# A change to a kernel

A Trainium2 kernel in raw Bass. Each change is traced through the code before it is run; then its result is given, and at the end why.

## The inputs

From the reference program:

~~~python
kernel_name = 'mk_gnn_preln_d4_gnn_r32_7e2ba3'
~~~

The reference program's inputs, by name, type and shape:

~~~text
x: float32 [3125, 128]
src: int32 [100000]
dst: int32 [100000]
edge_attr_16: float32 [100000, 16]
L0_gnn_Wl: float32 [128, 128]
L0_gnn_bl: float32 [128]
L0_gnn_Wr: float32 [128, 128]
L0_gnn_br: float32 [128]
L1_gnn_W: float32 [128, 128]
L1_gnn_a: float32 [4, 80]
L2_gnn_Ws: float32 [5, 128, 128]
L2_gnn_bs: float32 [5, 128]
L3_gnn_W: float32 [128, 128]
L3_gnn_b: float32 [128]
~~~

## The kernel

This version passes the check below. Parts that the changes do not touch are left out, as marked.

~~~python
import concourse.bass as bass
# ... lines 2 to 10 stand in the diff
NODES = 3125
EDGES = 100000
D = 128
TILES = -(-NODES // P)
PAD_NODES = P * TILES
STEPS = -(-EDGES // P)
PAD_EDGES = P * STEPS
HEADS, HEAD_D, EDGE_F = 4, 32, 16
ROUNDS = 5
RING = 2
K = 17
# ... lines 22 to 27 stand in the diff
SPARE = PAD_EDGES + 1
SCAN_ROWS = SPARE + P
WIDE = D + HEADS
PAYLOAD = 2 + HEADS
GROUP = 4
STEP_GROUPS = [(a, min(GROUP, K - a)) for a in range(0, K, GROUP)]
# ... lines 34 to 36 left out
P_SAGE, P_ATT, P_MAX, P_GCN_S, P_GCN_D = 0, 1, 2, 2 + ROUNDS, 3 + ROUNDS
J_L, J_R, J_WH, J_CONV, J_GCN = 0, 1, 2, 3, 3 + ROUNDS
class Steps:
    def __init__(self, eng, sem):
        self.eng, self.sem, self.n, self.at, self.outer = eng, sem, 0, None, []
    def __call__(self, ins):
        self.begin(ins)
        self.wait()
    def begin(self, ins):
        ins.then_inc(self.sem, 1)
        self.n += 1
    def wait(self):
        self.eng.wait_ge(self.sem, self.value())
    def value(self):
        return self.n if self.at is None else self.at + self.n
    def enter(self, turn, per):
        self.outer.append((self.n, self.at, per))
        self.at, self.n = turn * per + self.value(), 0
    def leave(self, turns):
        n, at, per = self.outer.pop()
        assert self.n == per, (self.n, per)
        self.n, self.at = n + per * turns, at
def build(nc, x, src, dst, edge_attr, Wl, Wr, W1, W2T, W3T, bl, br, b2, b3, att, out):
    es = ExitStack()
    with es:
        def sb(name, shape, dt=F32):
            return es.enter_context(nc.sbuf_tensor(name, shape, dt))
        def sem(name):
            return es.enter_context(nc.semaphore(name))
        table = nc.dram_tensor("table", (PAD_NODES, D), F32).ap()
        wide_table = nc.dram_tensor("wide_table", (PAD_NODES, WIDE), F32).ap()
        src_term_table = nc.dram_tensor("src_term_table", (PAD_NODES, HEADS), F32).ap()
# ... lines 69 to 74 stand in the diff
        H = sb("H", [P, TILES, D])
        R = sb("R", [P, TILES, D])
        U = sb("U", [P, TILES, D])
        V = sb("V", [P, TILES, D])
        src_i = sb("src_i", [P, STEPS], I32)
        dst_i = sb("dst_i", [P, STEPS], I32)
# ... lines 81 to 110 stand in the diff
        iota = sb("iota", [P, P])
        row = sb("row", [P, 1])
        ident = sb("ident", [P, P])
        ident_b = sb("ident_b", [P, P], F16)
# ... lines 115 to 121 stand in the diff
        attr_products = gathered[1][:].rearrange("p k w -> p (k w)")[:, 0:K * HEADS * EDGE_F]\
            .rearrange("p (k h f) -> p k h f", k=K, h=HEADS)
        degree = [sb("degree_s", [P, TILES]), sb("degree_d", [P, TILES])]
# ... lines 125 to 130 left out
        spare_row = sb("spare_row", [P, TILES])
# ... lines 132 to 144 left out
        state = sb("state", [P, D])
        joined_T = sb("joined_T", [P, P + 1])
        fix_rows = sb("fix_rows", [P, D])
        logit = sb("logit", [P, K, HEADS])
# ... lines 149 to 151 left out
        dst_term = sb("dst_term", [P, TILES, HEADS])
        src_term = sb("src_term", [P, TILES, HEADS])
        w_l, w_r, w_1, w_3 = (sb(n, [P, D]) for n in ("w_l", "w_r", "w_1", "w_3"))
        w_2 = sb("w_2", [P, ROUNDS, D])
        bias_l, bias_r, bias_3 = (sb(n, [P, D]) for n in ("bias_l", "bias_r", "bias_3"))
        bias_2 = sb("bias_2", [P, ROUNDS, D])
        att_w = sb("att_w", [P, HEADS, 2 * HEAD_D + EDGE_F])
        bank = [es.enter_context(nc.psum_tensor(f"bank{b}", [P, 512], F32)) for b in range(8)]
        delta_ps = bank[0][:, 0:TILES * (K + 1)].rearrange("p (t k) -> p t k", k=K + 1)
# ... lines 161 to 173 stand in the diff
        weights_loaded = sem("weights_loaded")
        vec = sem("vec")
        constants_made = sem("constants_made")
        zeros_made = sem("zeros_made")
        zeros_stored = sem("zeros_stored")
        count_hot_made = sem("count_hot_made")
        count_hot_used = sem("count_hot_used")
        counted = sem("counted")
# ... lines 182 to 205 left out
        rows_free = sem("rows_free")
        index_copied = sem("index_copied")
        gathering = sem("gathering")
        rows_gathered = [sem(f"rows_gathered{s}") for s in range(RING)]
        chunk_scanned = sem("chunk_scanned")
        running_stored = sem("running_stored")
        scan_slot_free = sem("scan_slot_free")
        logits_shifted = sem("logits_shifted")
        exps_made = sem("exps_made")
# ... lines 215 to 233 left out
        src_terms_ready = sem("src_terms_ready")
        src_terms_stored = sem("src_terms_stored")
# ... lines 236 to 241 stand in the diff
        gelu_made = sem("gelu_made")
        out_ready = sem("out_ready")
        out_stored = sem("out_stored")
# ... lines 245 to 250 stand in the diff
            sp.dma_start(src_i[:], per_edge(src)).then_inc(edges_loaded, 16)
            sp.dma_start(dst_i[:], per_edge(dst)).then_inc(edges_loaded, 16)
            sp.wait_ge(zeros_made, 1)
            with nc.allow_non_contiguous_dma(reason="one word of each partition"):
                sp.dma_start(key_before_i[1:P, :], per_edge(dst)[0:P - 1, STEPS - 1:STEPS]).then_inc(edges_loaded, 16)
            sp.dma_start(X[:], by_node(x)).then_inc(x_loaded, 16)
            for tile, a in ((w_l[:], Wl), (w_r[:], Wr), (w_1[:], W1), (w_3[:], W3T),
# ... lines 258 to 263 left out
                sp.dma_start(tile, a).then_inc(weights_loaded, 16)
            sp.dma_start(src_term_at_start[0:PAD_EDGES, :].rearrange("(p s) h -> p (s h)", s=STEPS),
                         terms[:].rearrange("p s h -> p (s h)")).then_inc(zeros_stored, 16)
            for r in running:
                sp.dma_start(r[ZERO_ROW:ZERO_ROW + 1, :], terms[0:1, 0:D // HEADS, :].rearrange("p s h -> p (s h)"))\
                    .then_inc(zeros_stored, 16)
                sp.dma_start(r[SPARE:SCAN_ROWS, :], terms[:, 0:D // HEADS, :].rearrange("p s h -> p (s h)"))\
                    .then_inc(zeros_stored, 16)
            sp.sem_inc(payload_free, RING)
            with sp.Fori(0, LOOPS) as i:
                for s in range(RING):
                    sp.wait_ge(scattered[s], (i + 1) * (16 * K))
                    sp.sem_inc(payload_free, 1)
            sorted_pk = payload_sorted.rearrange("(p s) c -> p s c", s=STEPS)
# ... lines 278 to 283 stand in the diff
                    sp.dma_start(by_node(end_table[order]), end[order][:].unsqueeze(2)).then_inc(ends_stored, 16)
            store_ends(0)
            def store_table(groups_before, rows):
                for g, (a, m) in enumerate(TILE_GROUPS):
                    sp.wait_ge(table_ready, groups_before + g + 1)
                    sp.dma_start(by_node(table)[:, a:a + m, :], rows[:, a:a + m, :]).then_inc(table_stored, 16)
            def store_running(pass_no, order):
                with sp.Fori(0, LOOPS) as i:
                    for s in range(RING):
                        n = i * RING + s + pass_no * CHUNKS
                        sp.wait_ge(chunk_scanned, n + 1)
                        sp.dma_start(running_pk[order][:, bass.ds((i * RING + s) * (K * D), K * D)],
                                     scanned[s][:].rearrange("p k d -> p (k d)")).then_inc(running_stored, 16)
# ... lines 297 to 302 stand in the diff
            with nc.allow_non_contiguous_dma(reason="four words of each node"):
                sp.dma_start(by_node(src_term_table), src_term[:]).then_inc(src_terms_stored, 16)
# ... lines 305 to 310 stand in the diff
                .then_inc(src_terms_loaded, 16)
            store_running(P_ATT, 0)
            store_table(NTG, U)
            with sp.Fori(0, ROUNDS - 1) as r:
                store_running(r + P_MAX, 1)
                store_table((r + 2) * NTG, U)
# ... lines 317 to 320 left out
            sp.wait_ge(out_ready, 1)
            sp.dma_start(by_node(out), X[:]).then_inc(out_stored, 16)
            sp.wait_ge(out_stored, 16)
            sp.wait_ge(zeros_stored, 16 * 5)
            sp.wait_ge(table_stored, 16 * NTG * (ROUNDS + 2))
        @block.gpsimd
        def _(pool):
            pool.iota(iota_i[:], pattern=[[1, P]], base=0, channel_multiplier=0).then_inc(iota_made, 1)
            pool.iota(row_i[:], pattern=[[0, 1]], base=0, channel_multiplier=1).then_inc(iota_made, 1)
            def gather(out_, table_, index, done):
                pool.indirect_dma_start(out=out_, out_offset=None, in_=table_,
                                        in_offset=bass.IndirectOffsetOnAxis(ap=index, axis=0)).then_inc(done, 16)
            def scatter(table_, index, rows, done):
                pool.indirect_dma_start(out=table_, out_offset=bass.IndirectOffsetOnAxis(ap=index, axis=0),
                                        in_=rows, in_offset=None).then_inc(done, 16)
# ... lines 336 to 342 left out
            def read_first_ends(order):
                pool.wait_ge(ends_stored, 16 * (order + 1))
                pool.wait_ge(key0_made, order + 1)
                gather(end_of_first[order][:], end_table[order], key0_i[order][:], first_ends_read)
            def gather_edges(pass_no, order, table_, width):
                with pool.Fori(0, LOOPS) as i:
                    for s in range(RING):
                        n = i * RING + s + pass_no * CHUNKS
                        pool.wait_ge(rows_free, n + 1)
# ... lines 352 to 360 stand in the diff
                gather(fix_rows[:], running[order], fix_row[order][:], fix_read)
                pool.wait_ge(fix_made, pass_no + 1)
                pool.sem_inc(gathering, 1)
                scatter(running[order], fix_row[order][:], fix_rows[:], fix_written)
                pool.wait_ge(fix_written, (pass_no + 1) * 16)
# ... lines 366 to 369 left out
            pool.wait_ge(zeros_stored, 16 * 5)
# ... lines 371 to 389 left out
            gather_edges(P_MAX + ROUNDS - 1, 1, table, D)
            read_nodes(P_MAX + ROUNDS - 1, 1)
            pool.wait_ge(table_stored, 16 * NTG * (ROUNDS + 2))
            gather_edges(P_GCN_S, 0, table, D)
            read_nodes(P_GCN_S, 0)
            gather_edges(P_GCN_D, 1, table, D)
# ... lines 396 to 415 stand in the diff
            offsets(1)
            pe.sem_inc(group_placed, RING)
            with pe.Fori(0, LOOPS) as i:
                for s in range(RING):
# ... lines 420 to 422 left out
                    for k in range(K):
                        last = nc.tensor.matmul(delta_ps[:, :, k + 1], hi_hot[s][:, k, :], lo_hot[s][:, k, :],
                                                start=True, stop=True)
                    last.then_inc(deltas_made, 1)
                    for g in range(NSG + 2):
                        if g < NSG:
# ... lines 429 to 431 left out
                            for j in range(m):
                                last = nc.tensor.transpose(hot_T_ps[r][:, j, :], hi_hot[s][:, a + j, :], ident_b[:])
                            last.then_inc(hot_T_made, 1)
                        if 1 <= g <= NSG:
# ... lines 436 to 439 left out
                            for j in range(m):
                                last = nc.tensor.matmul(same_ps[r][:, j, :], hi_hot_T[r][:, j, :], hi_hot_T[r][:, j, :],
                                                        start=True, stop=True)
                            last.then_inc(same_made, 1)
                        if g >= 2:
# ... lines 445 to 450 left out
                            for j in range(m):
                                for part in range(2):
                                    nc.tensor.matmul(place_ps[:, a + j, :], hi_hot_T[r][:, j, :],
                                                     place_parts[s][:, part, :, a + j], start=part == 0, stop=False)
                                last = nc.tensor.matmul(place_ps[:, a + j, :], same_hi[r][:, j, :],
                                                        lo_hot[s][:, a + j, :], start=False, stop=True)
                            last.then_inc(group_placed, 1)
# ... lines 458 to 463 stand in the diff
                    a, m = TILE_GROUPS[g]
                    ready(g)
                    if not (isinstance(job, int) and job == 0 and g < RING):
                        pe.wait_ge(tiles_T_copied, job * NTG + max(g - RING + 1, 0))
                    for j in range(m):
                        last = nc.tensor.transpose(hT_ps[g % RING][:, j, :], tiles[:, a + j, :], ident[:])
                    last.then_inc(tiles_T_made, 1)
                def products(g):
# ... lines 472 to 475 left out
                    for j in range(m):
                        last = nc.tensor.matmul(prod_ps[g % RING][:, j, :], hT[g % RING][:, j, :], weight,
                                                start=True, stop=True)
                    last.then_inc(product_made, 1)
# ... lines 480 to 484 left out
            def join(pass_no):
                pe.wait_ge(state_ready, pass_no + 1)
                nc.tensor.transpose(state_T_ps, state[:], ident[:]).then_inc(state_T_made, 1)
                pe.wait_ge(joined_T_made, pass_no + 1)
                nc.tensor.transpose(joined_ps, joined_T[:, 0:P], ident[:]).then_inc(joined_made, 1)
# ... lines 490 to 510 stand in the diff
            act.wait_ge(constants_made, 1)
            act.sem_inc(hot_T_copied, RING)
            with act.Fori(0, LOOPS) as i:
# ... lines 514 to 525 left out
            def transposed(job, g):
# ... lines 527 to 530 left out
                nc.scalar.activation(hT[g % RING][:, 0:m, :], hT_ps[g % RING][:, 0:m, :], ACT.Copy)\
                    .then_inc(tiles_T_copied, 1)
            def product(job):
                for g in range(NTG):
                    transposed(job, g)
# ... lines 536 to 555 stand in the diff
                        act.wait_ge(nodes_read[g], r * (16 * m) + 16 * m * (P_MAX + 1))
# ... lines 557 to 563 stand in the diff
            nc.scalar.activation(U[:], U[:], ACT.Gelu).then_inc(gelu_made, 1)
        @block.vector
        def _(dve):
            v = nc.vector
            step = Steps(dve, vec)
            tiles = lambda a: a[:].unsqueeze(2).broadcast_to([P, TILES, D])
            step(v.memset(terms[:], 0.0))
            step(v.memset(key_before_i[:], -1))
            dve.sem_inc(zeros_made, 1)
            step(v.memset(key_before_f[:], -1.0))
# ... lines 574 to 580 stand in the diff
            dve.wait_ge(iota_made, 2)
            step(v.tensor_copy(iota[:], iota_i[:]))
            step(v.tensor_copy(row[:], row_i[:]))
            step(v.tensor_scalar(ident[:], iota[:], row[:], None, ALU.is_equal))
            step(v.tensor_scalar(ident_b[:], iota[:], row[:], None, ALU.is_equal))
            step(v.tensor_scalar(later[:], iota[:], row[:], None, ALU.is_gt))
# ... lines 587 to 595 left out
            def one_hot(hot, width, value, n):
                return v.tensor_tensor(hot, iota[:, 0:width].unsqueeze(1).broadcast_to([P, K, width]),
                                       value[:, chunk(n)].unsqueeze(2).broadcast_to([P, K, width]), ALU.is_equal)
            with dve.Fori(0, LOOPS) as i:
                for s in range(RING):
                    n = i * RING + s
# ... lines 602 to 611 stand in the diff
                dve.wait_ge(offsets_made, order + 1)
                step(v.tensor_copy(tmp_2[:], offset_ps))
                step(v.tensor_scalar(end[order][:], end[order][:], tmp_2[:], None, ALU.add))
                step(v.tensor_tensor(start[order][:], end[order][:], degree[order][:], ALU.subtract))
                step(v.tensor_scalar(has_edges[order][:], degree[order][:], 0.0, None, ALU.is_gt))
                step(v.tensor_scalar(tmp_t[:], end[order][:], -1.0 - ZERO_ROW, None, ALU.add))
# ... lines 618 to 623 stand in the diff
            step(v.tensor_tensor(tmp_t[:], start[0][:], spare_row[:], ALU.subtract))
            step(v.tensor_tensor(tmp_t[:], tmp_t[:], has_edges[0][:], ALU.mult))
            step(v.tensor_tensor(start_row[:], tmp_t[:], spare_row[:], ALU.add))
            step(v.tensor_scalar(place_next[:], start[0][:], -float(HALF), None, ALU.add))
            dve.wait_ge(weights_loaded, 160)
            def all_hots(s, n):
                one_hot(hi_hot[s], P, src_hi, n)
                one_hot(lo_hot[s], TILES, src_lo, n).then_inc(hot_made, 1)
# ... lines 632 to 685 left out
            def read_product(job, add):
                for g, (a, m) in enumerate(TILE_GROUPS):
                    dve.wait_ge(product_made, job * NTG + g + 1)
                    to, got = U[:, a:a + m, :], prod_ps[g % RING][:, 0:m, :]
# ... lines 690 to 697 left out
            bias = lambda b: (lambda a, m: b.unsqueeze(1).broadcast_to([P, m, D]))
            dve.wait_ge(x_loaded, 16)
# ... lines 700 to 705 stand in the diff
                step(v.tensor_copy(key0_i[order][:], key[:, 0:1]))
            def fixes(order):
                dve.wait_ge(first_ends_read, 16 * (order + 1))
                step(v.tensor_scalar(tmp_1[:], row[:], float(STEPS), float(STEPS), ALU.mult, ALU.add))
# ... lines 710 to 725 left out
            step(v.tensor_copy(dst_i[:], sorted_sb[:, :, 0]))
            dve.sem_inc(rows_free, RING)
# ... lines 728 to 741 stand in the diff
                dve.sem_inc(logits_shifted, 1)
                dve.wait_ge(exps_made, n + 1)
                step(v.tensor_reduce(top[:], logit[:], AX.X, ALU.add))
# ... lines 745 to 751 stand in the diff
                one_hot(dhi_hot[s], P, dst_hi, m)
# ... lines 753 to 782 stand in the diff
                across = unbroken[order] if op == ALU.add else unbroken_limit
                step(v.tensor_tensor_scan(joined_T[:, 1:], across[:], state_T_ps, neutral, reset, op))
                dve.sem_inc(joined_T_made, 1)
                dve.wait_ge(joined_made, pass_no + 1)
                dve.wait_ge(fix_read, (pass_no + 1) * 16)
                step(v.tensor_tensor(fix_rows[:], fix_rows[:], joined_ps, op))
                dve.sem_inc(fix_made, 1)
# ... lines 790 to 796 stand in the diff
            step(v.tensor_tensor(R[:], R[:], tiles(tmp_t), ALU.mult))
            dve.sem_inc(product_input, 1)
            drained(read_product(J_R, lambda a, m: U[:, a:a + m, :]))
            product_done(J_R)
            step(v.tensor_scalar(U[:], U[:], 0.0, None, ALU.max))
            step(v.tensor_tensor(V[:], U[:], U[:], ALU.mult))
# ... lines 803 to 813 left out
            for term, a0 in ((dst_term, HEAD_D), (src_term, 0)):
# ... lines 815 to 818 left out
                step(v.tensor_reduce(term[:], V[:].rearrange("p t (h e) -> p t h e", h=HEADS), AX.X, ALU.add))
# ... lines 820 to 823 left out
            runs(1, tmp_1[:])
# ... lines 825 to 830 stand in the diff
                step(v.tensor_tensor_scan(terms[:, :, h], cont[0][:], terms[:, :, h], 0.0, ALU.mult, ALU.add))
            step(v.tensor_tensor(terms[:], terms[:], sorted_sb[:, :, 2:PAYLOAD], ALU.add))
            scan_edges(P_ATT, 0, ALU.add, cont[0], attention)
            nodes(P_ATT)
            step(v.tensor_scalar(V[:], R[:], 0.0, None, ALU.min))
            dve.sem_inc(elu_input, 1)
            dve.wait_ge(elu_exp, 1)
            step(v.tensor_scalar(V[:], V[:], -1.0, None, ALU.add))
            step(v.scalar_tensor_tensor(out=R[:], in0=R[:], scalar=0.0, in1=V[:], op0=ALU.max, op1=ALU.add))
            step(v.tensor_tensor(X[:], X[:], R[:], ALU.add))
            normalise(4)
            dve.sem_inc(product_input, 1)
# ... lines 843 to 864 stand in the diff
            step(v.tensor_tensor(stat[:], degree[0][:], degree[1][:], ALU.add))
# ... lines 866 to 906 left out
~~~

## The check

Each version is built for the chip and then run in the instruction-level simulator with its race detector on. The run must end, and the outputs must be finite and agree with the reference within bounds. A version can fail by a data race, a semaphore race, a deadlock, NaN or inf, wrong values, a read of memory that it has not written, or a refusal by the build. The simulator fills memory that was never written with NaN and refuses most reads of bytes that still belong to an earlier tile.

## Change 1, to the kernel above

~~~diff
--- before.py
+++ after.py
@@ -2,9 +2,12 @@
 from concourse import mybir
 from concourse.alu_op_type import AluOpType as ALU
 from contextlib import ExitStack
+import numpy as np
 F32 = mybir.dt.float32
 F16 = mybir.dt.float16
+BF16 = mybir.dt.bfloat16
 I32 = mybir.dt.int32
+I16 = mybir.dt.int16
 ACT = mybir.ActivationFunctionType
 AX = mybir.AxisListType
 P = 128
@@ -22,6 +25,13 @@
 CHUNKS = STEPS // K
 LOOPS = CHUNKS // RING
 assert K * CHUNKS == STEPS and LOOPS * RING == CHUNKS
+KP = 3
+KG = K - KP
+PARTS = 3
+HOT_TILES = 5
+HOT_GROUPS = TILES // HOT_TILES
+assert HOT_TILES * HOT_GROUPS == TILES
+FETCHED = CHUNKS * KP
 BIG = 3.4028234e38
 HALF = PAD_EDGES // 2
 ZERO_ROW = PAD_EDGES
@@ -69,6 +79,7 @@
         end_table = [nc.dram_tensor(f"end_table_{o}", (PAD_NODES, 1), F32).ap() for o in "sd"]
         payload_sorted = nc.dram_tensor("payload_sorted", (PAD_EDGES, PAYLOAD), F32).ap()
         src_term_at_start = nc.dram_tensor("src_term_at_start", (PAD_EDGES + PAD_NODES, HEADS), F32).ap()
+        fetched_ids = [nc.dram_tensor(f"fetched_ids_{o}", (FETCHED, P), I16).ap() for o in "sd"]
         running = [nc.dram_tensor(f"running_{o}", (SCAN_ROWS, D), F32).ap() for o in "sd"]
         running_pk = [r[0:PAD_EDGES, :].rearrange("(p s) d -> p (s d)", s=STEPS) for r in running]
         X = sb("X", [P, TILES, D])
@@ -81,30 +92,50 @@
         ids = [dst_i, src_i]
         key = sb("key", [P, STEPS])
         dst_f = sb("dst_f", [P, STEPS])
-        src_hi = sb("src_hi", [P, STEPS + K])
-        src_lo = sb("src_lo", [P, STEPS + K])
-        dst_hi = sb("dst_hi", [P, STEPS + K])
-        dst_lo = sb("dst_lo", [P, STEPS + K])
         cont = [sb("cont_s", [P, STEPS]), sb("cont_d", [P, STEPS])]
         limit = sb("limit", [P, STEPS])
         sorted_sb = sb("sorted_sb", [P, STEPS, PAYLOAD])
         terms = sb("terms", [P, STEPS, HEADS])
+        dst_hi, dst_lo = (terms[:].rearrange("p s h -> p (s h)")[:, h * STEPS:(h + 1) * STEPS] for h in range(2))
+        def carver(tile):
+            at = [0]
+            def take(shape, dt=F32):
+                words = -(-int(np.prod(shape)) * mybir.dt.size(dt) // 4)
+                view = tile[:, at[0]:at[0] + words].bitcast(dt)[:, 0:int(np.prod(shape))]
+                at[0] += words
+                names = "abcd"[:len(shape)]
+                return view.rearrange(f"p ({' '.join(names)}) -> p {' '.join(names)}",
+                                      **dict(zip(names, shape))) if len(shape) > 1 else view
+            return take
+        region = sb("region", [P, 6200])
+        take = carver(region[:])
+        src_hi = take([STEPS + K])
+        src_lo = take([STEPS + K])
+        lo_hot = [take([K, TILES], F16) for s in range(RING)]
+        place_tables = [take([TILES, K + 1]) for s in range(RING)]
+        place_parts = [take([2, TILES, K + 1], F16) for s in range(RING)]
+        not_first = take([TILES, K + 1])
+        hi_hot_T = [take([GROUP, P], F16) for s in range(RING)]
+        same_hi = [take([GROUP, P], F16) for s in range(RING)]
+        attr = [take([K, EDGE_F]) for s in range(RING)]
+        payload = [take([K, PAYLOAD]) for s in range(RING)]
+        take = carver(region[:])
+        parts = take([TILES, PARTS, WIDE], BF16)
+        fetched = take([KP, PARTS * WIDE])
+        node_hot = [sb(f"node_hot{s}", [P, HOT_TILES, KP * P], BF16) for s in range(RING)]
+        ids_row = [sb(f"ids_row{s}", [P, KP * P], I16) for s in range(RING)]
+        id_columns = sb("id_columns", [P, FETCHED])
+        id_rows = sb("id_rows", [P, P], I16)
+        node_id = sb("node_id", [P, TILES])
         gathered = [sb(f"gathered{s}", [P, K, WIDE]) for s in range(RING)]
         scanned = [sb(f"scanned{s}", [P, K, D]) for s in range(RING)]
         index_ring = [sb(f"index_ring{s}", [P, K], I32) for s in range(RING)]
         hi_hot = [scanned[s][:].rearrange("p k d -> p (k d)").bitcast(F16)[:, 0:K * P]
                   .rearrange("p (k n) -> p k n", k=K) for s in range(RING)]
-        lo_hot = [sb(f"lo_hot{s}", [P, K, TILES], F16)[:] for s in range(RING)]
         in_r = R[:].rearrange("p t d -> p (t d)").bitcast(F16)
         dhi_hot = [in_r[:, s * K * P:(s + 1) * K * P].rearrange("p (k n) -> p k n", k=K) for s in range(RING)]
         dlo_hot = [in_r[:, RING * K * P + s * K * TILES:RING * K * P + (s + 1) * K * TILES]
                    .rearrange("p (k n) -> p k n", k=K) for s in range(RING)]
-        place_tables = [sb(f"place_tables{s}", [P, TILES, K + 1]) for s in range(RING)]
-        place_parts = [sb(f"place_parts{s}", [P, 2, TILES, K + 1], F16) for s in range(RING)]
-        hi_hot_T = [sb(f"hi_hot_T{s}", [P, GROUP, P], F16) for s in range(RING)]
-        same_hi = [sb(f"same_hi{s}", [P, GROUP, P], F16) for s in range(RING)]
-        attr = [sb(f"attr{s}", [P, K, EDGE_F]) for s in range(RING)]
-        payload = [sb(f"payload{s}", [P, K, PAYLOAD]) for s in range(RING)]
         hT = [sb(f"hT{s}", [P, GROUP, P]) for s in range(RING)]
         iota_i = sb("iota_i", [P, P], I32)
         row_i = sb("row_i", [P, 1], I32)
@@ -115,7 +146,6 @@
         later = sb("later", [P, P])
         ones = sb("ones", [P, P])
         zeros_b = sb("zeros_b", [P, P], F16)
-        not_first = sb("not_first", [P, TILES, K + 1])
         place_next = sb("place_next", [P, TILES])
         place_products = gathered[0][:].rearrange("p k w -> p (k w)")[:, 0:K * TILES]\
             .rearrange("p (k t) -> p k t", k=K)
@@ -161,13 +191,15 @@
         place_ps = bank[1][:, 0:K * TILES].rearrange("p (k t) -> p k t", k=K)
         same_ps = [bank[3 + s][:, :].rearrange("p (j e) -> p j e", j=GROUP) for s in range(RING)]
         hot_T_ps = [bank[b][:, 0:256].bitcast(F16).rearrange("p (j e) -> p j e", j=GROUP) for b in (2, 5)]
-        count_ps = [bank[6][:, 0:TILES], bank[7][:, 0:TILES]]
-        offset_ps = bank[6][:, 32:33]
+        count_ps = [bank[6][:, 0:TILES], bank[0][:, 0:TILES]]
+        offset_ps = bank[4][:, 0:1]
         hT_ps = [bank[s][:, :].rearrange("p (j n) -> p j n", j=GROUP) for s in range(RING)]
         prod_ps = [bank[2 + s][:, :].rearrange("p (j o) -> p j o", j=GROUP) for s in range(RING)]
         state_T_ps = bank[4][:, 0:P]
-        joined_ps = bank[5][:, 0:P]
-        unbroken_ps = bank[6][:, 0:P]
+        joined_ps = bank[4][:, 0:P]
+        unbroken_ps = bank[4][:, 0:P]
+        id_rows_ps = bank[4][:, 0:P]
+        fetched_ps = [bank[5 + j] for j in range(KP)]
         iota_made = sem("iota_made")
         edges_loaded = sem("edges_loaded")
         x_loaded = sem("x_loaded")
@@ -236,6 +268,16 @@
         src_terms_scattered = sem("src_terms_scattered")
         src_terms_loaded = sem("src_terms_loaded")
         first_terms_read = sem("first_terms_read")
+        id_columns_made = sem("id_columns_made")
+        id_rows_T_made = sem("id_rows_T_made")
+        id_rows_made = sem("id_rows_made")
+        ids_stored = sem("ids_stored")
+        parts_ready = sem("parts_ready")
+        ids_loaded = [sem(f"ids_loaded{s}") for s in range(RING)]
+        node_hot_made = sem("node_hot_made")
+        node_hot_used = sem("node_hot_used")
+        fetched_copied = sem("fetched_copied")
+        fetched_summed = sem("fetched_summed")
         elu_input = sem("elu_input")
         elu_exp = sem("elu_exp")
         gelu_input = sem("gelu_input")
@@ -245,6 +287,7 @@
         block = es.enter_context(nc.Block())
         by_node = lambda t: t.rearrange("(p t) d -> p t d", t=TILES)
         chunk = lambda n: bass.ds(n * K, K)
+        ID_SPANS = [(a, min(P, FETCHED - a)) for a in range(0, FETCHED, P)]
         @block.sync
         def _(sp):
             per_edge = lambda a: a.rearrange("(p s) -> p s", s=STEPS)
@@ -278,6 +321,10 @@
             sp.dma_start(sorted_sb[:], sorted_pk).then_inc(sorted_loaded, 16)
             with nc.allow_non_contiguous_dma(reason="one word of each partition"):
                 sp.dma_start(key_before_f[1:P, :], sorted_pk[0:P - 1, STEPS - 1, 1:2]).then_inc(sorted_loaded, 16)
+            def store_ids(order):
+                for c, (a, m) in enumerate(ID_SPANS):
+                    sp.wait_ge(id_rows_made, order * len(ID_SPANS) + c + 1)
+                    sp.dma_start(fetched_ids[order][a:a + m, :], id_rows[0:m, :]).then_inc(ids_stored, 16)
             def store_ends(order):
                 sp.wait_ge(ends_made, order + 1)
                 with nc.allow_non_contiguous_dma(reason="a word of each node"):
@@ -297,6 +344,7 @@
                         sp.wait_ge(running_stored, (n + 1) * 16)
                         sp.sem_inc(scan_slot_free, 1)
             sp.sem_inc(scan_slot_free, RING)
+            store_ids(0)
             store_table(0, H)
             store_running(P_SAGE, 0)
             sp.wait_ge(src_terms_ready, 1)
@@ -305,6 +353,7 @@
                 sp.dma_start(by_node(wide_table)[:, :, 0:D], U[:]).then_inc(wide_stored, 16)
                 sp.dma_start(by_node(wide_table)[:, :, D:WIDE], dst_term[:]).then_inc(wide_stored, 16)
             store_ends(1)
+            store_ids(1)
             sp.wait_ge(src_terms_scattered, 16 * TILES)
             sp.dma_start(terms[:].rearrange("p s h -> p (s h)"),
                          src_term_at_start[0:PAD_EDGES, :].rearrange("(p s) h -> p (s h)", s=STEPS))\
@@ -352,9 +401,8 @@
                         pool.tensor_copy(index_ring[s][:], ids[order][:, chunk(i * RING + s)]).then_inc(index_copied, 1)
                         pool.wait_ge(index_copied, n + 1)
                         pool.sem_inc(gathering, 1)
-                        for k in range(K):
-                            to = gathered[s][:].rearrange("p k w -> p (k w)")[:, k * width:(k + 1) * width]
-                            gather(to, table_, index_ring[s][:, k:k + 1], rows_gathered[s])
+                        for k in range(KG):
+                            gather(gathered[s][:, k, 0:width], table_, index_ring[s][:, k:k + 1], rows_gathered[s])
             def read_nodes(pass_no, order):
                 pool.wait_ge(scan_slot_free, (pass_no + 1) * CHUNKS + RING)
                 pool.sem_inc(gathering, 1)
@@ -396,20 +444,23 @@
             read_nodes(P_GCN_D, 1)
         @block.tensor
         def _(pe):
-            def count(order, his, los):
+            def count_begin(order):
                 nc.tensor.matmul(count_ps[order], zeros_b[:], zeros_b[:, 0:TILES], start=True, stop=False)
-                with pe.Fori(0, LOOPS) as i:
-                    for s in range(RING):
-                        pe.wait_ge(count_hot_made, i * RING + s + 1 + order * CHUNKS)
-                        for k in range(K):
-                            last = nc.tensor.matmul(count_ps[order], his[s][:, k, :], los[s][:, k, :],
-                                                    start=False, stop=False)
-                        last.then_inc(count_hot_used, 1)
+            def count_chunk(order, m, s, his, los):
+                pe.wait_ge(count_hot_made, m + 1 + order * CHUNKS)
+                for k in range(K):
+                    last = nc.tensor.matmul(count_ps[order], his[s][:, k, :], los[s][:, k, :], start=False, stop=False)
+                last.then_inc(count_hot_used, 1)
+            def count_end(order):
                 nc.tensor.matmul(count_ps[order], zeros_b[:], zeros_b[:, 0:TILES], start=False, stop=True)\
                     .then_inc(counted, 1)
             pe.wait_ge(constants_made, 1)
             pe.sem_inc(count_hot_used, RING)
-            count(0, hi_hot, lo_hot)
+            count_begin(0)
+            with pe.Fori(0, LOOPS) as i:
+                for s in range(RING):
+                    count_chunk(0, i * RING + s, s, hi_hot, lo_hot)
+            count_end(0)
             def offsets(n):
                 pe.wait_ge(totals_made, n)
                 nc.tensor.matmul(offset_ps, later[:], tmp_1[:], start=True, stop=True).then_inc(offsets_made, 1)
@@ -458,6 +509,30 @@
             def spread_unbroken(order):
                 pe.wait_ge(diag_made, order + 1)
                 nc.tensor.matmul(unbroken_ps, ones[:], diag[:], start=True, stop=True).then_inc(unbroken_read, 1)
+            def transpose_ids(order):
+                for c, (a, m) in enumerate(ID_SPANS):
+                    pe.wait_ge(id_columns_made, order * len(ID_SPANS) + c + 1)
+                    nc.tensor.transpose(id_rows_ps[0:m, :], id_columns[:, a:a + m], ident[:]).then_inc(id_rows_T_made, 1)
+            def fetch(pass_no, width, beside=None):
+                with pe.Fori(0, LOOPS) as i:
+                    pe.wait_ge(parts_ready, pass_no + 1)
+                    for s in range(RING):
+                        n = i * RING + s + pass_no * CHUNKS
+                        pe.wait_ge(fetched_copied, n + 1)
+                        for g in range(HOT_GROUPS):
+                            r = (s * HOT_GROUPS + g) % RING
+                            pe.wait_ge(node_hot_made, n * HOT_GROUPS + g + 1)
+                            for b in range(HOT_TILES):
+                                t = g * HOT_TILES + b
+                                for j in range(KP):
+                                    last = nc.tensor.matmul(fetched_ps[j][:, 0:PARTS * width],
+                                                            node_hot[r][:, b, j * P:(j + 1) * P], parts[:, t, :, 0:width],
+                                                            start=t == 0, stop=t == TILES - 1)
+                            last.then_inc(node_hot_used, 1)
+                        if beside:
+                            beside(i * RING + s, s)
+            pe.sem_inc(node_hot_used, RING)
+            transpose_ids(0)
             spread_unbroken(0)
             def product(job, tiles, weight, ready):
                 def transposes(g):
@@ -490,21 +565,26 @@
             inputs = lambda n: (lambda g: pe.wait_ge(product_input, n) if g == 0 else None)
             pe.wait_ge(weights_loaded, 160)
             product(J_L, H, w_l[:], inputs(1))
-            count(1, dhi_hot, dlo_hot)
+            count_begin(1)
+            fetch(P_SAGE, D, lambda m, s: count_chunk(1, m, s, dhi_hot, dlo_hot))
+            count_end(1)
             join(P_SAGE)
             product(J_R, R, w_r[:], inputs(2))
             product(J_WH, H, w_1[:], inputs(3))
             offsets(2)
+            transpose_ids(1)
             spread_unbroken(1)
+            fetch(P_ATT, WIDE)
             join(P_ATT)
             product(J_CONV, H, w_2[:, 0, :], inputs(4))
             with pe.Fori(0, ROUNDS - 1) as r:
+                fetch(r + P_MAX, D)
                 join(r + P_MAX)
                 product(r + J_CONV + 1, R, w_2[:, bass.ds(r + 1, 1), :].rearrange("p a o -> p (a o)"),
                         lambda g: pe.wait_ge(silu_made, r * NTG + g + 1))
-            join(P_MAX + ROUNDS - 1)
-            join(P_GCN_S)
-            join(P_GCN_D)
+            for pass_no in (P_MAX + ROUNDS - 1, P_GCN_S, P_GCN_D):
+                fetch(pass_no, D)
+                join(pass_no)
             product(J_GCN, R, w_3[:], inputs(5))
         @block.scalar
         def _(act):
@@ -536,20 +616,47 @@
             def root(n):
                 act.wait_ge(squares_summed, n)
                 nc.scalar.activation(stat2[:], stat[:], ACT.Sqrt).then_inc(roots_made, 1)
+            def load_ids(pass_no, order, m, s):
+                act.dma_start(ids_row[s][:], fetched_ids[order].rearrange("(a c) p -> a (c p)", a=1)
+                              [:, bass.ds(m * (KP * P), KP * P)].broadcast_to([P, KP * P])).then_inc(ids_loaded[s], 16)
+            def copy_fetched(pass_no, order, width, attend=False):
+                act.wait_ge(ids_stored, 16 * len(ID_SPANS) * (order + 1))
+                for s in range(RING):
+                    load_ids(pass_no, order, s, s)
+                def body(i, s, ahead):
+                    m = i * RING + s
+                    n = m + pass_no * CHUNKS
+                    act.wait_ge(node_hot_used, n * HOT_GROUPS + HOT_GROUPS + RING)
+                    act.wait_ge(fetched_summed, n + 1)
+                    for j in range(KP):
+                        last = nc.scalar.activation(fetched[:, j, 0:PARTS * width], fetched_ps[j][:, 0:PARTS * width],
+                                                    ACT.Copy)
+                    last.then_inc(fetched_copied, 1)
+                    if ahead:
+                        load_ids(pass_no, order, m + RING, s)
+                    if attend:
+                        act.wait_ge(logits_shifted, m + 1)
+                        nc.scalar.activation(logit[:], logit[:], ACT.Exp).then_inc(exps_made, 1)
+                with act.Fori(0, LOOPS - 1) as i:
+                    for s in range(RING):
+                        body(i, s, True)
+                for s in range(RING):
+                    body(LOOPS - 1, s, False)
+            act.sem_inc(fetched_copied, 1)
             root(1)
             product(J_L)
+            copy_fetched(P_SAGE, 0, D)
             product(J_R)
             root(2)
             root(3)
             product(J_WH)
-            with act.Fori(0, CHUNKS) as i:
-                act.wait_ge(logits_shifted, i + 1)
-                nc.scalar.activation(logit[:], logit[:], ACT.Exp).then_inc(exps_made, 1)
+            copy_fetched(P_ATT, 0, WIDE, attend=True)
             act.wait_ge(elu_input, 1)
             nc.scalar.activation(V[:], V[:], ACT.Exp).then_inc(elu_exp, 1)
             root(4)
             product(J_CONV)
             with act.Fori(0, ROUNDS - 1) as r:
+                copy_fetched(r + P_MAX, 1, D)
                 for g in range(NTG + 1):
                     if g < NTG:
                         a, m = TILE_GROUPS[g]
@@ -557,7 +664,10 @@
                         nc.scalar.activation(R[:, a:a + m, :], R[:, a:a + m, :], ACT.Silu).then_inc(silu_made, 1)
                     if g >= 1:
                         transposed(r + J_CONV + 1, g - 1)
+            copy_fetched(P_MAX + ROUNDS - 1, 1, D)
             root(5)
+            copy_fetched(P_GCN_S, 0, D)
+            copy_fetched(P_GCN_D, 1, D)
             root(6)
             product(J_GCN)
             act.wait_ge(gelu_input, 1)
@@ -574,7 +684,7 @@
             step(v.memset(ones[:], 1.0))
             step(v.memset(zeros_b[:], 0.0))
             step(v.memset(joined_T[:], 0.0))
-            for a in (src_hi, src_lo, dst_hi, dst_lo):
+            for a in (src_hi, src_lo):
                 step(v.memset(a[:, STEPS:], 0.0))
             step(v.memset(not_first[:], 1.0))
             step(v.memset(not_first[:, :, 0], 0.0))
@@ -602,10 +712,9 @@
                     dve.wait_ge(count_hot_used, n + 1)
                     one_hot(hi_hot[s], P, src_hi, n)
                     one_hot(lo_hot[s], TILES, src_lo, n).then_inc(count_hot_made, 1)
+            dve.wait_ge(zeros_stored, 16 * 5)
             split(dst_i, dst_f, dst_hi, dst_lo)
             def bounds(order):
-                dve.wait_ge(counted, order + 1)
-                step(v.tensor_copy(degree[order][:], count_ps[order]))
                 step(v.tensor_tensor_scan(end[order][:], ones[:, 0:TILES], degree[order][:], 0.0, ALU.mult, ALU.add))
                 step(v.tensor_copy(tmp_1[:], end[order][:, TILES - 1:TILES]))
                 dve.sem_inc(totals_made, 1)
@@ -618,6 +727,8 @@
                 step(v.tensor_tensor(tmp_t[:], tmp_t[:], has_edges[order][:], ALU.mult))
                 step(v.tensor_scalar(last_row[order][:], tmp_t[:], float(ZERO_ROW), None, ALU.add))
                 dve.sem_inc(ends_made, 1)
+            dve.wait_ge(counted, 1)
+            step(v.tensor_copy(degree[0][:], count_ps[0]))
             bounds(0)
             step(v.tensor_scalar(tmp_1[:], row[:], float(TILES), float(PAD_EDGES), ALU.mult, ALU.add))
             step(v.tensor_scalar(spare_row[:], iota[:, 0:TILES], tmp_1[:], None, ALU.add))
@@ -700,6 +811,26 @@
             normalise(1)
             dve.sem_inc(table_ready, NTG)
             dve.sem_inc(product_input, 1)
+            def node_rows_of_steps(order):
+                step(v.tensor_copy(id_columns[:].rearrange("p (c j) -> p c j", j=KP),
+                                   ids[order][:].rearrange("p (c k) -> p c k", k=K)[:, :, KG:K]))
+                for c, (a, m) in enumerate(ID_SPANS):
+                    n = order * len(ID_SPANS) + c
+                    dve.sem_inc(id_columns_made, 1)
+                    dve.wait_ge(id_rows_T_made, n + 1)
+                    if n:
+                        dve.wait_ge(ids_stored, 16 * n)
+                    step(v.tensor_copy(id_rows[0:m, :], id_rows_ps[0:m, :]))
+                    dve.sem_inc(id_rows_made, 1)
+            def make_parts(pieces):
+                for a, rows, rest in pieces:
+                    part = lambda c: parts[:, :, c, a:a + rows.shape[-1]]
+                    step(v.tensor_copy(part(0), rows))
+                    step(v.tensor_tensor(rest, rows, part(0), ALU.subtract))
+                    step(v.tensor_copy(part(1), rest))
+                    step(v.tensor_tensor(rest, rest, part(1), ALU.subtract))
+                    step(v.tensor_copy(part(2), rest))
+                dve.sem_inc(parts_ready, 1)
             def runs(order, before):
                 v.tensor_tensor(cont[order][:, 1:], key[:, 1:], key[:, 0:STEPS - 1], ALU.is_equal)
                 v.tensor_tensor(cont[order][:, 0:1], key[:, 0:1], before, ALU.is_equal)
@@ -728,14 +859,16 @@
             step(v.tensor_copy(key[:], sorted_sb[:, :, 1]))
             runs(0, key_before_f[:])
             dve.sem_inc(key0_made, 1)
+            node_rows_of_steps(0)
+            step(v.tensor_scalar(node_id[:], spare_row[:], -float(PAD_EDGES), None, ALU.add))
+            make_parts([(0, H[:], V[:])])
             fixes(0)
             drained(read_product(J_L, bias(bias_l[:])))
             product_done(J_L)
             step(v.tensor_tensor(U[:], U[:], bias_r[:].unsqueeze(1).broadcast_to([P, TILES, D]), ALU.add))
-            def attention(n, s, first):
-                rows = gathered[s][:].rearrange("p k w -> p (k w)").rearrange("p (k w) -> p k w", w=WIDE)
+            def attention(n, s):
                 over = lambda a: a[:].unsqueeze(2).broadcast_to([P, K, HEADS])
-                step(v.tensor_tensor(logit[:], rows[:, :, D:WIDE], terms[:, chunk(n), :], ALU.add))
+                step(v.tensor_tensor(logit[:], gathered[s][:, :, D:WIDE], terms[:, chunk(n), :], ALU.add))
                 step(v.scalar_tensor_tensor(out=logit[:], in0=logit[:], scalar=0.2, in1=logit[:], op0=ALU.mult, op1=ALU.max))
                 step(v.tensor_reduce(top[:], logit[:], AX.X, ALU.max))
                 step(v.tensor_tensor(logit[:], logit[:], over(top), ALU.subtract))
@@ -745,7 +878,7 @@
                 step(v.reciprocal(top[:], top[:]))
                 step(v.tensor_tensor(logit[:], logit[:], over(top), ALU.mult))
                 step(v.tensor_tensor(scanned[s][:].rearrange("p k (h e) -> p k h e", h=HEADS),
-                                     rows[:, :, 0:D].rearrange("p k (h e) -> p k h e", h=HEADS),
+                                     gathered[s][:, :, 0:D].rearrange("p k (h e) -> p k h e", h=HEADS),
                                      logit[:].unsqueeze(3).broadcast_to([P, K, HEADS, HEAD_D]), ALU.mult))
             def count_dst(m, s):
                 dve.wait_ge(count_hot_used, m + 1 + CHUNKS)
@@ -753,30 +886,55 @@
                 one_hot(dlo_hot[s], TILES, dst_lo, m).then_inc(count_hot_made, 1)
             def scan_edges(pass_no, order, op, gate, message=None, beside=None):
                 reset, neutral = (ALU.mult, 0.0) if op == ALU.add else (ALU.min, -BIG)
+                width = WIDE if message else D
+                def hot_group(i, s, g):
+                    n = i * RING + s + pass_no * CHUNKS
+                    r = (s * HOT_GROUPS + g) % RING
+                    if g == 0:
+                        dve.wait_ge(ids_loaded[s], (i + 1) * 16 + pass_no * (16 * LOOPS))
+                    dve.wait_ge(node_hot_used, n * HOT_GROUPS + g + 1)
+                    for b in range(HOT_TILES):
+                        t = g * HOT_TILES + b
+                        last = v.tensor_scalar(node_hot[r][:, b, :], ids_row[s][:], node_id[:, t:t + 1], None, ALU.is_equal)
+                    last.then_inc(node_hot_made, 1)
+                def body(i, s, ahead):
+                    m = i * RING + s
+                    n = m + pass_no * CHUNKS
+                    dve.wait_ge(fetched_copied, n + 2)
+                    rows = gathered[s][:, KG:K, 0:width]
+                    part = lambda c: fetched[:, :, c * width:(c + 1) * width]
+                    step(v.tensor_tensor(rows, part(0), part(1), ALU.add))
+                    step(v.tensor_tensor(rows, rows, part(2), ALU.add))
+                    dve.sem_inc(fetched_summed, 1)
+                    if beside:
+                        beside(m, s)
+                    dve.wait_ge(rows_gathered[s], (i + 1) * (16 * KG) + pass_no * (16 * KG * LOOPS))
+                    dve.wait_ge(scan_slot_free, n + 1)
+                    if message:
+                        message(m, s)
+                    for k in range(K):
+                        before = scanned[s][:, k - 1, :] if k else state[:]
+                        row = (scanned if message else gathered)[s][:, k, 0:D]
+                        step.wait()
+                        step.begin(v.scalar_tensor_tensor(out=scanned[s][:, k, :], in0=before,
+                                                          scalar=gate[:, bass.ds(m * K + k, 1)], in1=row,
+                                                          op0=reset, op1=op))
+                        if ahead and k % KP == KP - 1 and k // KP < HOT_GROUPS:
+                            hot_group(i + s, (s + 1) % RING, k // KP)
+                    step.wait()
+                    dve.sem_inc(chunk_scanned, 1)
+                    dve.sem_inc(rows_free, 1)
+                    step.begin(v.tensor_copy(state[:], scanned[s][:, K - 1, :]))
                 step.begin(v.memset(state[:], neutral))
-                with dve.Fori(0, LOOPS) as i:
-                    step.enter(i, RING * (K + 1 + (8 if message else 0)))
+                for g in range(HOT_GROUPS):
+                    hot_group(0, 0, g)
+                with dve.Fori(0, LOOPS - 1) as i:
+                    step.enter(i, RING * (K + 3 + (8 if message else 0)))
                     for s in range(RING):
-                        m = i * RING + s
-                        n = m + pass_no * CHUNKS
-                        step.wait()
-                        dve.wait_ge(rows_gathered[s], (i + 1) * (16 * K) + pass_no * (16 * K * LOOPS))
-                        dve.wait_ge(scan_slot_free, n + 1)
-                        if message:
-                            message(m, s, None)
-                        rows = scanned[s][:] if message else \
-                            gathered[s][:].rearrange("p k w -> p (k w)")[:, 0:K * D].rearrange("p (k d) -> p k d", d=D)
-                        for k in range(K):
-                            before = scanned[s][:, k - 1, :] if k else state[:]
-                            step(v.scalar_tensor_tensor(out=scanned[s][:, k, :], in0=before,
-                                                        scalar=gate[:, bass.ds(m * K + k, 1)], in1=rows[:, k, :],
-                                                        op0=reset, op1=op))
-                        dve.sem_inc(chunk_scanned, 1)
-                        dve.sem_inc(rows_free, 1)
-                        if beside:
-                            beside(m, s)
-                        step.begin(v.tensor_copy(state[:], scanned[s][:, K - 1, :]))
-                    step.leave(LOOPS)
+                        body(i, s, True)
+                    step.leave(LOOPS - 1)
+                for s in range(RING):
+                    body(LOOPS - 1, s, s == 0)
                 step.wait()
                 dve.sem_inc(state_ready, 1)
                 dve.wait_ge(state_T_made, pass_no + 1)
@@ -790,7 +948,10 @@
             def nodes(pass_no):
                 for g, (a, m) in enumerate(TILE_GROUPS):
                     dve.wait_ge(nodes_read[g], 16 * m * (pass_no + 1))
+            dve.sem_inc(fetched_summed, 1)
             scan_edges(P_SAGE, 0, ALU.add, cont[0], beside=count_dst)
+            dve.wait_ge(counted, 2)
+            step(v.tensor_copy(degree[1][:], count_ps[1]))
             nodes(P_SAGE)
             step(v.tensor_scalar(tmp_t[:], degree[0][:], 1.0, None, ALU.max))
             step(v.reciprocal(tmp_t[:], tmp_t[:]))
@@ -825,6 +986,8 @@
             dve.sem_inc(key0_made, 1)
             step(v.tensor_scalar(limit[:], cont[1][:], -0.5, None, ALU.add))
             step(v.tensor_scalar(limit[:], limit[:], BIG, 2.0, ALU.mult, ALU.mult))
+            node_rows_of_steps(1)
+            make_parts([(0, U[:], V[:]), (D, dst_term[:], V[:, :, 0:HEADS])])
             fixes(1)
             dve.wait_ge(first_terms_read, 16)
             for h in range(HEADS):
@@ -843,22 +1006,26 @@
             for g in read_product(J_CONV, bias(bias_2[:, 0, :])):
                 dve.wait_ge(product_read, J_CONV * NTG + g + 1)
                 dve.sem_inc(table_ready, 1)
+            make_parts([(0, U[:], V[:])])
             with dve.Fori(0, ROUNDS - 1) as r:
-                step.enter(r, 1 + CHUNKS * (K + 1) + 2)
+                step.enter(r, 1 + CHUNKS * (K + 3) + 2 + 5)
                 scan_edges(r + P_MAX, 1, ALU.max, limit)
                 for g in read_product(r + J_CONV + 1,
                                       lambda a, m: bias_2[:, bass.ds(r + 1, 1), :].broadcast_to([P, m, D])):
                     dve.wait_ge(product_read, (r + J_CONV + 1) * NTG + g + 1)
                     dve.sem_inc(table_ready, 1)
+                make_parts([(0, U[:], V[:])])
                 step.leave(ROUNDS - 1)
             scan_edges(P_MAX + ROUNDS - 1, 1, ALU.max, limit)
             nodes(P_MAX + ROUNDS - 1)
             step(v.tensor_tensor(X[:], X[:], R[:], ALU.add))
             normalise(5)
             dve.sem_inc(table_ready, NTG)
+            make_parts([(0, H[:], V[:])])
             scan_edges(P_GCN_S, 0, ALU.add, cont[0])
             nodes(P_GCN_S)
             step(v.tensor_copy(V[:], R[:]))
+            dve.sem_inc(parts_ready, 1)
             scan_edges(P_GCN_D, 1, ALU.add, cont[1])
             nodes(P_GCN_D)
             step(v.tensor_tensor(R[:], R[:], V[:], ALU.add))
~~~

### Trace

1. Hunks in order.
- Constants: KP=3, KG=14, PARTS=3, HOT_TILES=HOT_GROUPS=5, FETCHED=138. With TILES=25, STEPS=782, CHUNKS=46 and LOOPS=23, both asserts hold.
- DRAM `fetched_ids` is added.
- SBUF: `region` is carved twice, `dst_hi`/`dst_lo` move into `terms`, and `node_hot`, `ids_row`, `id_columns`, `id_rows`, `node_id` are new.
- PSUM: `count_ps[1]` goes to bank 0; `offset_ps`, `joined_ps`, `unbroken_ps`, `id_rows_ps` to bank 4; `fetched_ps` to banks 5 to 7.
- Ten semaphore names are added.
- Sync: `store_ids`. Pool: 14 gathers per chunk instead of 17.
- PE: split count, `transpose_ids`, `fetch`. Act: `load_ids`, `copy_fetched`. DVE: `node_rows_of_steps`, `make_parts`, a new `scan_edges`.

2. Does the carve fit 6200 words? First use: 799+799+426+900+900+450+512+512+544+204 = 6046. Second: `parts` 25*3*132/2 = 4950, `fetched` 3*396 = 1188, total 6138. Both fit.

3. Does SBUF fit? Removed: 6046 words plus 1598 for the dst pair, 30576 bytes. Added: 24800+7680+1536+552+256+100 = 34924. Growth is 4348. The printed tiles come to roughly 208600 bytes, while the Trainium skill's SBUF page gives about 208 KiB (212992) usable on trn2. Lines 125-130, 132-144 and 149-151 are left out, so the exact total cannot be formed. The hidden names seen in use (`end`, `start`, `diag`, `unbroken`, temporaries) suggest about 3 to 4 KB. This stays a residual risk, not a finding.

4. `dst_hi` in `terms`: the zero source must be fully read before `split`. Five DMAs read it: one `src_term_at_start` and two for each `running`. `dve.wait_ge(zeros_stored, 16 * 5)` is the full count. Sync reaches those DMAs after `zeros_made` only, so no cycle. The later load into `terms` waits for `src_terms_scattered`, which follows `src_terms_ready` from DVE after P_SAGE, so `count_dst` has finished. The dropped pad columns are not needed: `count_dst` reads m ≤ 45, ending at column 782.

5. Second use of `region`: is every old user finished at the first `make_parts`? The last users include the payload scatters. Sync waits `scattered[s]` through the last loop before loading `sorted_sb`, and DVE reads `sorted_sb` before `make_parts`. PE's reads of `same_hi` and `place_parts` feed the row indices of those same scatters. Act's first write of `fetched` waits `fetched_summed`, first incremented by DVE just before P_SAGE. Ordered, apart from left-out placement lines that the change does not touch.

6. Id transport. `id_columns[p, c*3+j]` takes step c*17+14+j. Span 0 transposes 128 columns and span 1 ten. PE waits `id_columns_made` 1, then 2; DVE increments the second time only after copying `id_rows` and waiting on PE. Before overwriting, DVE waits `ids_stored` 16, when sync cannot have issued the second store (`id_rows_made` 2 is missing). So 16 means the first store alone. Order 1 uses 32, then 48. Sync reaches `store_ids(0)` with only `store_ends(0)` ahead, made in `bounds(0)`. `store_ids(1)` precedes the wait on the scatter, and DVE makes these ids before `first_terms_read`. No cycle.

7. Matmul meaning. A row load covers words m*384 to m*384+383, so element j*128+e is the id of edge partition e. `node_id` = q*25+t, the `by_node` order. The output is [128 edges, 3*width], at most 396 of 512 fp32 in one bank. `start=t == 0` and `stop=t == 24` bracket each bank's group; j selects different banks, and the count group sits in bank 0, so no `start` clears another open group. Three bf16 pieces recover essentially all of an fp32 value, and one-hot products add zeros. Padding nodes must be finite, since 0*NaN would spread; x comes padded to 3200 rows and empty nodes read `ZERO_ROW`, so nothing printed makes them otherwise.

8. Handshake, chunk n of pass 0.
- `node_hot_used` starts at 2. Group G=5n+g waits G+1, meaning G-2 is done. Slots (5s+g)%2 run 0,1,0,1,0 then 1,0,1,0,1, matching G's parity.
- PE chunk 0 waits `fetched_copied` 1, given by `act.sem_inc`; chunk n needs n+1, so n-1 has been copied.
- Act waits `node_hot_used` 5n+7: all of chunk n. It waits `fetched_summed` n+1: chunk n-1 was summed.
- DVE waits `fetched_copied` n+2: chunk n was copied.
- DVE then builds chunk n+1 at k=2,5,8,11,14, which are groups 0 to 4.

Does `beside` close a cycle? PE's `count_chunk(m)` waits for hots that DVE makes in body m before chunk n+1's groups; DVE there needs `count_hot_used` m+47, that is chunk m-2. It advances.

9. Last trip: the loop covers i=0 to 21, and `hot_group(i + s, ...)` reaches (22,0). Then `body(22, 0, True)` makes (22,1), and `body(22, 1, False)` makes none. That gives 230 groups per pass, equal to PE's. `ids_loaded[s]` receives 1+22 loads, matching 16*LOOPS per pass. The load of m+2 is issued only after chunk m's groups are all used, so one DMA per semaphore is in flight and the DMA page's shared-count hazard does not arise.

10. Attention: act copies m, then waits `logits_shifted` m+1; DVE sums, shifts, then waits `exps_made` m+1. Next-chunk hots come after. No cycle.

11. Step counts: a body has 2+17+1 = K+3 increments, attention adds 8, and the inner assert holds. The outer round is 1+46*20+2+5, the five being `make_parts`. `parts_ready` reaches 1, 2, 3, then 7 after four rounds, 8 for GCN_S and 9 for GCN_D; every wait is pass_no+1.

12. Rewriting `parts`: DVE waited for the final `fetched_copied`, which act sends after all PE groups. The scratch `V` is free at each `make_parts`; for GCN_D, `V` holds R and only `parts_ready` is raised, since H is unchanged.

13. `gathered`: Pool writes k<14, DVE writes 14 to 16, disjoint bytes. Each `rows_gathered` wait uses 16*14. DVE waited on its own readers of n-2 through `step`.

14. PSUM sharing. Bank 0: DVE reads `count_ps[1]` after `counted` 2, and PE next writes bank 0 behind `product_input` 2, raised later. Bank 4: `joined_ps` is written after `joined_T_made`, which follows the scan that reads `state_T_ps`; the id transposes and `unbroken_ps` alternate through DVE increments. Banks 5 to 7 are gated by `fetched_copied`.

15. `dhi_hot` lies in R while the final counts may still run. Pool gathers nodes only after the fix, which needs `joined_made`; the PE page says matmuls complete in order, and `count_end(1)` precedes `join`.

16. Legality: bf16 against bf16 matmul, int16 compare with an fp32 `[P, 1]` scalar, PSUM only read by act and DVE; act's HWDGE DMA does not cast, and its source may repeat.

17. No fault was found. The riskiest new access is act's copy into `fetched` from banks 5 to 7; `act.wait_ge(fetched_summed, n + 1)` and PE's `pe.wait_ge(fetched_copied, n + 1)` close it. Forecast: passes, with SBUF space the main doubt.

Verdict before the run: it passes the check (chance of passing: 77 in 100).

### Result

The version passed the check.

## Why change 1 passed

A near version deadlocked:

~~~text
DeadlockException: Deadlock detected!
simulate(): machine quiescent with 44 timeline(s) still parked — deadlock:
  core 0 I-2432: parked on SemWait { wait: SyncWait { sync_type: semaphore, id: 108, ant_name: Some("count_hot_made"), wait_mode: sem_ge_reg, wait_value: None, wait_reg: Some("PE_tmp_2429") }, receive_overhead_ns: 29 }
  core 0 I-2450:
~~~

From that version to this one:

~~~diff
--- before.py
+++ after.py
@@ -515,6 +515,6 @@
                     nc.tensor.transpose(id_rows_ps[0:m, :], id_columns[:, a:a + m], ident[:]).then_inc(id_rows_T_made, 1)
             def fetch(pass_no, width, beside=None):
-                pe.wait_ge(parts_ready, pass_no + 1)
                 with pe.Fori(0, LOOPS) as i:
+                    pe.wait_ge(parts_ready, pass_no + 1)
                     for s in range(RING):
                         n = i * RING + s + pass_no * CHUNKS
@@ -907,4 +907,6 @@
                     step(v.tensor_tensor(rows, rows, part(2), ALU.add))
                     dve.sem_inc(fetched_summed, 1)
+                    if beside:
+                        beside(m, s)
                     dve.wait_ge(rows_gathered[s], (i + 1) * (16 * KG) + pass_no * (16 * KG * LOOPS))
                     dve.wait_ge(scan_slot_free, n + 1)
@@ -923,6 +925,4 @@
                     dve.sem_inc(chunk_scanned, 1)
                     dve.sem_inc(rows_free, 1)
-                    if beside:
-                        beside(m, s)
                     step.begin(v.tensor_copy(state[:], scanned[s][:, K - 1, :]))
                 step.begin(v.memset(state[:], neutral))
~~~

The tightest cycle in the new code joins PE and DVE during P_SAGE. PE fetches chunk m, runs `beside(i * RING + s, s)`, that is `count_chunk`, and only then fetches chunk m+1. While DVE scans chunk m it builds the one-hot groups of chunk m+1, and only two `node_hot` slots exist.

In the first trip `node_hot_used` stands at 2+5 = 7 once chunk 0 is used. Groups 5 and 6 need 6 and 7. Group 7, built after k=8, needs 8, so PE must have finished group 5. PE cannot reach it before `pe.wait_ge(count_hot_made, m + 1 + order * CHUNKS)`, here 47, is met; order 0 left 46.

Here DVE calls `beside(m, s)` just after `fetched_summed`, before any next-chunk group, so the 47th increment comes first. The near version called it after the scan: DVE stopped at group 7 and PE at 47. Its message shows a wait on `count_hot_made` with PE's register `PE_tmp_2429`. DVE's partner wait is cut off in the print, so that half rests on the counts in the code. The diff's other change, the `parts_ready` wait moved into PE's loop, does not touch this cycle: the code only raises that semaphore, so once met the wait passes on every later trip. The deciding rule comes from the code: each queue here takes its waits in program order, so an increment may not stand behind a wait that needs its consumer to move on past its own wait for that increment.

On a chip. No chip run of this version is shown, and a pass in the simulator leaves that open.

The trace in hindsight. The forecast was right. Step 8 decided it: it asked whether `beside` closes a cycle and answered that DVE makes those hots "before chunk n+1's groups". That is exactly the order which the near version lacked. Step 17 ranked another access, the copy into `fetched`, as riskiest.

Step 3 is false in "The printed tiles come to roughly 208600 bytes": the printed tiles sum to 207768 per partition. The build accepted the kernel, which settles the space doubt. Step 3's allowance for hidden names was a guess. Steps 5 and 7 rested partly on left-out lines, for the old users of `region` and for finite padding rows; the pass settles both for this simulator run.

To carry over. When a change lets one engine build ring slots for the next chunk ahead of time, check that every increment which the slot's consumer needs before reaching that chunk is issued before the builder's wait for a free slot. Run the first trip with the real slot count.
